# A change to a kernel

A Trainium2 kernel in Tile for eight cores. Each change is traced through the code before it is run; then its result is given, and at the end why.

## The inputs

From the reference program:

~~~python
kernel_name = 'mk_flamingo_gated_d1_seqx_r2_0164e8'
~~~

The reference program's inputs, by name, type and shape, before any split over the cores:

~~~text
x: bfloat16 [4, 2048, 512]
ctx_768: bfloat16 [4, 77, 384]
g_xattn: bfloat16 [1]
g_ffn: bfloat16 [1]
L0_xattn_Wq: bfloat16 [512, 1024]
L0_xattn_Wk: bfloat16 [384, 1024]
L0_xattn_Wv: bfloat16 [384, 1024]
L0_xattn_Wo: bfloat16 [1024, 512]
L0_xattn_bo: bfloat16 [512]
L0_ffn_W: bfloat16 [8, 512, 512]
L0_ffn_b: bfloat16 [8, 512]
L0_ffn_logits: bfloat16 [8]
L0_ffn_u: bfloat16 [8]
~~~

## The kernel

This version passes the check below.

~~~python
import math
from concourse import bass, mybir
from concourse.libnrt import ArmIdentity
from concourse.masks import make_identity
from concourse.kernels.custom_comms.operand import get_peer_info
ACT = mybir.ActivationFunctionType
ALU = mybir.AluOpType
AX = mybir.AxisListType
ENG = mybir.EngineType
BF = mybir.dt.bfloat16
F32 = mybir.dt.float32
U32 = mybir.dt.uint32
H, DH, J = 16, 64, 77
D, CD, ID = 512, 384, 1024
NT = 8
PW = 2 * J
UW = 8 * J
VS = 128 + PW
EPS = 1e-5
SCALE = 0.125
N_ARMS = 128
XG = (2, 2, 4)
HB = 2 * PW
def input_shard_spec():
    return {
        "x": (("core_a", "core_b"), "hbm", None),
        "ctx_768": (("core_a", "core_b"), None, None),
        "L0_xattn_Wq": (None, "hbm"),
        "L0_xattn_Wk": (None, "hbm"),
        "L0_xattn_Wv": (None, "hbm"),
        "L0_xattn_Wo": ("hbm", None),
    }
def _root_table():
    arms = [ArmIdentity(k, n=N_ARMS) for k in range(N_ARMS)]
    return {(a.node_id_4, a.logical): a.pa for a in arms}
def kernel(tc, ins, outs):
    nc = tc.nc
    ins = {k: (v[:] if len(v.shape) == 1 else v[tuple([slice(None)] * len(v.shape))]) for k, v in ins.items()}
    x, ctx = ins["x"], ins["ctx_768"]
    out = outs[0][:, :, :].flatten_outer_dims()
    xin = x.flatten_outer_dims().rearrange("(t p) d -> p t d", p=128)
    roots = _root_table()
    with (
        tc.sbuf_pool(name="const", bufs=1) as cp,
        tc.sbuf_pool(name="stat", bufs=6) as sp,
        tc.sbuf_pool(name="work", bufs=3) as wp,
        tc.psum_pool(name="psS", bufs=2) as psS,
        tc.psum_pool(name="psT", bufs=2) as psT,
        tc.psum_pool(name="psM", bufs=2) as psM,
        tc.collective(replica_groups=[list(range(8))],
                      shared_outs=[(recv := cp.tile([128, 7, NT, D], BF, name="recv"))[:],
                                   (aoth := cp.tile([128, 4, UW + 2], BF, name="aoth"))[:],
                                   (both := cp.tile([128, 5, D], BF, name="both"))[:]], sems=NT + 3) as cc,
        tc.manual_schedule(engines={ENG.PE, ENG.Activation, ENG.DVE, ENG.Pool}),
    ):
        ys = cp.tile([128, NT, D], BF, name="ys")
        x_t = [cp.tile([128, n, D], BF, name=f"xg{i}") for i, n in enumerate(XG)]
        x_sb = [x_t[i][:, j, :] for i, n in enumerate(XG) for j in range(n)]
        ctx_sb = cp.tile([J, CD], BF, name="ctx")
        wk = cp.tile([128, 3, 512], BF, name="wk")
        wq = [cp.tile([128, 4, 256], BF, name=f"wq{i}") for i in range(2)]
        wv = cp.tile([128, 3, 512], BF, name="wv")
        wo = cp.tile([128, 4, D], BF, name="wo")
        wf = cp.tile([128, 4, D], BF, name="wf")
        wfc = cp.tile([128, 4, D], BF, name="wfc")
        bf_bc = cp.tile([128, D], BF, name="bf_bc")
        bo_sb = cp.tile([1, D], BF, name="bo_sb")
        g_sb = cp.tile([128, 2], BF, name="g_sb")
        lu = cp.tile([1, 2, 8], BF, name="lu")
        def xload(i):
            t0 = sum(XG[:i])
            (nc.scalar if i == 2 else nc.sync).dma_start(x_t[i][:], xin[:, t0:t0 + XG[i], :])
        nc.scalar.dma_start(wk[:], ins["L0_xattn_Wk"].rearrange("(c p) n -> p c n", p=128))
        nc.scalar.preload_act_table_set("natural_log_exp_and_others")
        nc.scalar.dma_start(g_sb[:, 0:1], ins["g_xattn"].partition_broadcast(128))
        nc.scalar.dma_start(g_sb[:, 1:2], ins["g_ffn"].partition_broadcast(128))
        nc.scalar.dma_start(lu[:, 0, :], ins["L0_ffn_logits"].unsqueeze(0))
        nc.scalar.dma_start(lu[:, 1, :], ins["L0_ffn_u"].unsqueeze(0))
        nc.sync.dma_start(ctx_sb[:], ctx[0])
        for i in range(2):
            nc.sync.dma_start(wq[i][:], ins["L0_xattn_Wq"].rearrange("(c p) n -> p c n", p=128)
                              [:, :, i * 256:(i + 1) * 256])
        xload(0)
        nc.sync.dma_start(wv[:], ins["L0_xattn_Wv"].rearrange("(c p) n -> p c n", p=128))
        nc.sync.dma_start(bo_sb[:], ins["L0_xattn_bo"].unsqueeze(0))
        nc.sync.dma_start(wo[:], ins["L0_xattn_Wo"].rearrange("(c p) n -> p c n", p=128))
        xload(1)
        ident = cp.tile([128, 128], BF, name="ident")
        make_identity(nc, ident[:])
        kbd = cp.tile([128, 4, PW], BF, name="kbd")
        vz = cp.tile([128, 4 * VS], BF, name="vz")
        bown = cp.tile([128, 5, D], BF, name="bown")
        aown = cp.tile([128, 4, UW + 2], BF, name="aown")
        nc.gpsimd.memset(aown[:, :, UW:UW + 2], 1.0)
        ab, bb = [aown, aoth], [bown, both]
        wqT = cp.tile([128, 4, D], BF, name="wqT")
        xTs = [cp.tile([128, 4, 128], BF, name=f"xT{t}") for t in range(NT)]
        ctxT = cp.tile([128, 3, J], BF, name="ctxT")
        warm = cp.tile([128, 512], BF, name="warm")
        nc.vector.memset(warm[:].bitcast(U32), 0)
        epsb = cp.tile([128, 1], F32, name="epsb")
        nc.vector.memset(epsb[:], EPS)
        lnsc = cp.tile([128, 1], F32, name="lnsc")
        nc.vector.memset(lnsc[:], math.log(SCALE))
        nmean = cp.tile([128, 128], BF, name="nmean")
        nc.vector.memset(nmean[:], -1.0 / D)
        nc.vector.memset(kbd[:].bitcast(U32), 0)
        nc.vector.memset(vz[:].bitcast(U32), 0)
        NP = 4
        pbuf = []
        for i in range(NP):
            pb = cp.tile([128, 5 * 128], BF, name=f"pb{i}")
            nc.vector.memset(pb[:, UW:], 0.0)
            if i % 2 == 0:
                nc.vector.memset(pb[:, UW:UW + 1], 1.0)
            pbuf.append(pb)
        bsel = cp.tile([1, 128], BF, name="bsel")
        nc.vector.memset(bsel[:], 0.0)
        th = cp.tile([128, 2], F32, name="th")
        def gates(step):
            if step == 0:
                nc.scalar.activation(th[:], g_sb[:], ACT.Exp, scale=2.0)
                nc.gpsimd.tensor_scalar(th[:], th[:], 1.0, None, ALU.add)
            else:
                nc.vector.reciprocal(th[:], th[:])
                nc.gpsimd.tensor_scalar(th[:], th[:], -2.0, 1.0, ALU.mult, ALU.add)
                r = UW - 4 * 128
                nc.gpsimd.tensor_copy(bsel[:, r:r + 1], th[0:1, 0:1])
        sel = cp.tile([1, 64], F32, name="sel")
        lmax, lsum, gum, z, mx = sel[:, 0:1], sel[:, 1:2], sel[:, 8:16], sel[:, 16:24], sel[:, 24:32]
        ex = sel[:, 32:40]
        idx = cp.tile([1, 8], U32, name="idx")
        def expert(step):
            if step == 0:
                nc.vector.tensor_reduce(lmax, lu[:, 0, :], AX.X, ALU.max)
                nc.gpsimd.tensor_tensor(z, lu[:, 0, :], lmax.to_broadcast([1, 8]), ALU.subtract)
            elif step == 1:
                nc.scalar.activation(gum, lu[:, 1, :], ACT.Ln)
                nc.scalar.activation(ex, z, ACT.Exp)
                nc.scalar.activation(gum, gum, ACT.Ln, scale=-1.0)
            elif step == 2:
                nc.vector.tensor_reduce(lsum, ex, AX.X, ALU.add)
            elif step == 3:
                nc.scalar.activation(lsum, lsum, ACT.Ln)
                nc.gpsimd.tensor_tensor(z, z, lsum.to_broadcast([1, 8]), ALU.subtract)
                nc.gpsimd.tensor_tensor(z, z, gum, ALU.subtract)
            else:
                nc.vector.max(mx, z)
                nc.vector.max_index(idx[:], mx, z)
                e = nc.sync.value_load(idx[0:1, 0:1], min_val=0, max_val=7)
                nc.sync.dma_start(
                    wf[:], ins["L0_ffn_W"][bass.ds(e, 1), :, :].rearrange("o (c p) n -> p (o c) n", p=128))
                nc.sync.dma_start(
                    bf_bc[:], ins["L0_ffn_b"][bass.ds(e, 1), :].rearrange("o d -> (o d)").partition_broadcast(128))
        def warm_up(n):
            ps = psM.tile([128, 512], F32, tag="M", name="warm_ps")
            for _ in range(n):
                nc.tensor.matmul(ps[:], warm[:, 0:128], warm[:], start=True, stop=True)
        def stats(src, ag):
            st = sp.tile([128, 6], F32, tag="bst", name="bst")
            nc.vector.bn_stats(st[:], src)
            nc.vector.bn_aggr(ag, st[:])
        sx = cp.tile([128, NT], F32, name="sx")
        sxx = cp.tile([128, NT], F32, name="sxx")
        rs1 = cp.tile([128, NT], F32, name="rs1")
        junk = cp.tile([128, D], BF, name="junk")
        def ln1_sq(t):
            nc.scalar.activation(junk[:], x_sb[t], ACT.Square, accum_out=sxx[:, t:t + 1])
        def ln1_mean(t):
            s1 = sx[:, t:t + 1]
            nc.scalar.activation(s1, s_ps[t, 0][:, 1, HB:HB + 1], ACT.Square, scale=1.0 / D)
            nc.gpsimd.tensor_scalar(s1, s1, -1.0, EPS, ALU.mult, ALU.add)
        def ln1_rstd(t):
            rs = rs1[:, t:t + 1]
            nc.scalar.activation(rs, sxx[:, t:t + 1], ACT.Ln, bias=sx[:, t:t + 1], scale=1.0 / D)
            nc.scalar.activation(rs, rs, ACT.Exp, bias=lnsc[:], scale=-0.5)
        xT_ps = {}
        def xT(t):
            xT_ps[t] = psT.tile([128, 5, 128], BF, tag="T", name="xT_ps")
            for k in range(4):
                nc.tensor.transpose(xT_ps[t][:, k, :], x_sb[t][:, k * 128:(k + 1) * 128], ident[:])
        def xT_copy(t, eng=nc.scalar.copy):
            eng(xTs[t][:], xT_ps[t][:, 0:4, :])
        wm = cp.tile([128, 4], F32, name="wm")
        wm_ps = psS.tile([128, 2, 512], F32, tag="S", name="wm_ps")
        def wq_mean(j):
            for i in (2 * j, 2 * j + 1):
                for k in range(4):
                    nc.tensor.matmul(wm_ps[:, j, i:i + 1], wq[j][:, k, (i % 2) * 128:(i % 2 + 1) * 128],
                                     nmean[:, 0:1], start=k == 0, stop=k == 3)
            nc.vector.tensor_copy(wm[:, 2 * j:2 * j + 2], wm_ps[:, j, 2 * j:2 * j + 2])
        def wq_t(i):
            pool, tag = (psT, "T") if i % 2 else (psM, "M")
            ps = pool.tile([128, 5, 128], BF, tag=tag, name="wT_ps")
            for k in range(4):
                nc.tensor.transpose(ps[:, k, :], wq[i // 2][:, k, (i % 2) * 128:(i % 2 + 1) * 128], ident[:])
            dst, src = wqT[:, i, :].rearrange("p (k r) -> p k r", k=4), ps[:, 0:4, :]
            if i % 2:
                nc.scalar.activation(dst, src, ACT.Identity, bias=wm[:, i:i + 1])
            else:
                nc.vector.tensor_scalar(dst, src, wm[:, i:i + 1], None, ALU.add)
        def afold(c):
            if c == 2:
                ps = [psM.tile([128, 512], F32, tag="M", name="a_ps") for _ in range(2)]
            else:
                a2 = psS.tile([128, 2, 512], F32, tag="S", name="a_ps")
                ps = [a2[:, 0, :], a2[:, 1, :]]
            for i in range(4):
                nc.tensor.matmul(ps[i // 2][:, (i % 2) * PW:(i % 2 + 1) * PW],
                                 wqT[:, i, c * 128:(c + 1) * 128], kbd[:, i, :], start=True, stop=True)
            lo = nc.scalar.copy(aown[:, c, 0:HB], ps[0][:, 0:HB])
            hi = nc.vector.tensor_copy(aown[:, c, HB:UW], ps[1][:, 0:HB])
            tc.declare_no_dep(hi.ins, lo.ins, reason="they use different banks and columns")
        def ctx_t():
            ct = psT.tile([128, 5, 128], BF, tag="T", name="cT_ps")
            for k in range(3):
                nc.tensor.transpose(ct[:, k, :J], ctx_sb[:, k * 128:(k + 1) * 128], ident[:J, :J])
            nc.vector.tensor_copy(ctxT[:], ct[:, 0:3, :J])
        def proj(w):
            ps = psT.tile([128, 320], F32, tag="T", name="kv_ps")
            for i in range(4):
                for k in range(3):
                    nc.tensor.matmul(ps[:, i * J:(i + 1) * J], w[:, k, i * 128:(i + 1) * 128],
                                     ctxT[:, k, :], start=k == 0, stop=k == 2)
            return ps[:, 0:4 * J].rearrange("p (i j) -> p i j", i=4)
        def kproj():
            src = proj(wk)
            lo = nc.scalar.copy(kbd[0:64, :, 0:J], src[0:64])
            hi = nc.vector.tensor_copy(kbd[64:128, :, J:PW], src[64:128])
            tc.declare_no_dep(hi.ins, lo.ins, reason="they use different partitions")
        def vproj():
            src = proj(wv)
            dst = vz[:].rearrange("p (i w) -> p i w", w=VS)
            lo = nc.scalar.mul(dst[0:64, :, 0:J], src[0:64], th[0:64, 0:1])
            hi = nc.vector.tensor_scalar(dst[64:128, :, J:PW], src[64:128], th[64:128, 0:1], None, ALU.mult)
            tc.declare_no_dep(hi.ins, lo.ins, reason="they use different partitions")
        def bfold(c):
            pool, tag = (psT, "T") if c % 2 else (psM, "M")
            ps = pool.tile([128, 512], F32, tag=tag, name="b_ps")
            prs = [i for i in (c - 1, c) if 0 <= i < 4]
            for n, i in enumerate(prs):
                w0 = i * 256 + (c - i) * 128
                nc.tensor.matmul(ps[:], vz[:, w0:w0 + 128], wo[:, i, :],
                                 start=n == 0, stop=n == len(prs) - 1 and c < 4)
            if c == 4:
                nc.tensor.matmul(ps[:], bsel[:], bo_sb[:], start=False, stop=True)
            if c % 2:
                nc.vector.tensor_copy(bown[:, c, :], ps[:])
            else:
                nc.scalar.copy(bown[:, c, :], ps[:])
        def swap(dst, src, sem):
            for arm in tc.SwitchCoreId([ENG.Pool], n=N_ARMS):
                pi = get_peer_info(arm.pa, roots[(arm.node_id_4, arm.logical ^ 1)])
                cc.remote_dma(dst[:], src[:], remote_sem=sem, pid=pi.peer_pid,
                              routing_id=pi.peer_routing_id, dma_engine_mask=pi.peer_dma_mask)
                back = get_peer_info(roots[(arm.node_id_4, arm.logical ^ 1)], arm.pa)
                cc.wait_inc(sem, bin(back.peer_dma_mask).count("1"), acquire=[dst[:]])
        s_ps, pes, sms, pbs, pts, o_ps, x2s, x2Ts, x2ps = {}, {}, {}, {}, {}, {}, {}, {}, {}
        def s_mm(t, u):
            ps = s_ps[t, u] = psS.tile([128, 2, 512], F32, tag="S", name="s_ps")
            for k in range(4):
                for b in range(2):
                    n = HB + 1 if (u, b) == (0, 1) else HB
                    nc.tensor.matmul(ps[:, b, 0:n], xTs[t][:, k, :], ab[u][:, k, b * HB:b * HB + n],
                                     start=k == 0, stop=False, skip_group_check=True)
        nms, p_ps = {}, {}
        def s_max(t, u):
            nm = nms[t, u] = sp.tile([128, 8], BF, tag="nm", name="nm")
            sv = s_ps[t, u][:, :, 0:2 * PW]
            nc.vector.tensor_reduce(nm[:], sv.rearrange("p b (h j) -> p b h j", j=J), AX.X, ALU.max,
                                    negate=True)
        def s_sub(t, u):
            for b in range(2):
                nc.tensor.matmul(s_ps[t, u][:, b, 0:2 * PW], ident[:],
                                 nms[t, u][:, 4 * b:4 * b + 4].unsqueeze(2).to_broadcast([128, 4, J]),
                                 start=False, stop=True, skip_group_check=True)
        diffs = {}
        def s_sub_dve(t, u):
            df = diffs[t, u] = wp.tile([128, UW], F32, tag="df", name="df")
            nc.vector.tensor_tensor(df[:].rearrange("p (b h j) -> p b h j", b=2, j=J),
                                    s_ps[t, u][:, :, 0:2 * PW].rearrange("p b (h j) -> p b h j", j=J),
                                    nms[t, u][:].rearrange("p (b h) -> p b h", b=2).unsqueeze(3)
                                    .to_broadcast([128, 2, 4, J]), ALU.add)
        def s_exp(t, u):
            pe = pes[t, u] = wp.tile([128, UW], BF, tag="pe", name="pe")
            if (t, u) in diffs:
                nc.scalar.activation(pe[:], diffs[t, u][:], ACT.Exp, scale=rs1[:, t:t + 1])
                return
            nc.scalar.activation(pe[:].rearrange("p (b n) -> p b n", b=2), s_ps[t, u][:, :, 0:2 * PW],
                                 ACT.Exp, scale=rs1[:, t:t + 1])
        def s_sum(t, u):
            sm = sms[t, u] = sp.tile([128, 8], F32, tag="sm", name="sm")
            nc.vector.tensor_reduce(sm[:], pes[t, u][:].rearrange("p (h j) -> p h j", j=J), AX.X, ALU.add)
        def s_rec(t, u):
            nc.vector.reciprocal(sms[t, u][:], sms[t, u][:])
        def s_norm(t, u):
            pb = pbs[t, u] = pbuf[2 * (t % 2) + u]
            eng = nc.vector if (t, u) == (NT - 1, 1) else nc.gpsimd
            eng.tensor_tensor(pb[:, 0:UW].rearrange("p (h j) -> p h j", j=J),
                                    pes[t, u][:].rearrange("p (h j) -> p h j", j=J),
                                    sms[t, u][:].unsqueeze(2).to_broadcast([128, 8, J]), ALU.mult)
        def p_t(t, u):
            pt = psT.tile([128, 5, 128], BF, tag="T", name="pT_ps")
            for c in range(5):
                nc.tensor.transpose(pt[:, c, :], pbs[t, u][:, c * 128:(c + 1) * 128], ident[:])
            p_ps[t, u] = pt
        def p_copy(t, u):
            pts[t, u] = wp.tile([128, 5, 128], BF, tag="pts", name="pts")
            nc.scalar.copy(pts[t, u][:], p_ps[t, u][:])
        def out_mm(t, u, cs=range(5)):
            if u == 0:
                if t == NT - 1:
                    o_ps[t] = psS.tile([128, 2, 512], F32, tag="S", name="o7_ps")[:, 0, :]
                else:
                    o_ps[t] = psM.tile([128, 512], F32, tag="M", name="o_ps")
            for c in cs:
                nc.tensor.matmul(o_ps[t][:], pts[t, u][:, c, :], bb[u][:, c, :], start=u == 0 and c == 0,
                                 stop=u == 1 and c == 4)
        r2s, x1bs, f_ps = {}, {}, {}
        def resid(t):
            x2s[t] = wp.tile([128, D], BF, tag="x2", name="x1")
            nc.vector.tensor_tensor(x2s[t][:], o_ps[t][:], x_sb[t], ALU.add)
        ag2 = {}
        def ln2_stats(t):
            ag2[t] = sp.tile([128, 2], F32, tag="bag", name="bag")
            stats(x2s[t][:], ag2[t][:])
        def ln2_rstd(t):
            r = r2s[t] = sp.tile([128, 1], F32, tag="rs", name="rs")
            nc.scalar.activation(r[:], ag2[t][:, 1:2], ACT.Ln, bias=epsb[:])
            nc.scalar.activation(r[:], r[:], ACT.Exp, scale=-0.5)
        def add_bias(t):
            x1bs[t] = wp.tile([128, D], F32, tag="x1b", name="x1b")
            nc.gpsimd.tensor_tensor(x1bs[t][:], x2s[t][:], bf_bc[:], ALU.add)
        def x2_t(t):
            x2ps[t] = psT.tile([128, 5, 128], BF, tag="T", name="x2T_ps")
            for k in range(4):
                nc.tensor.transpose(x2ps[t][:, k, :], x2s[t][:, k * 128:(k + 1) * 128], ident[:])
        def x2_copy(t):
            x2Ts[t] = wp.tile([128, 4, 128], BF, tag="x2T", name="x2T")
            nc.scalar.copy(x2Ts[t][:], x2ps[t][:, 0:4, :])
        def ffn_mm(t):
            f_ps[t] = psM.tile([128, 512], F32, tag="M", name="f_ps")
            for k in range(4):
                nc.tensor.matmul(f_ps[t][:], x2Ts[t][:, k, :], wfc[:, k, :], start=k == 0, stop=k == 3)
        def ffn_add(t):
            nc.vector.scalar_tensor_tensor(ys[:, t, :], f_ps[t][:], r2s[t][:, 0:1], x1bs[t][:], ALU.mult, ALU.add)
        rows = out[1024:, :].rearrange("(s t p) d -> p s t d", s=7, t=NT)
        def send(t):
            groups = [(1, 4, cc.sems[t]), (4, 8, cc.sems[NT])] if t == NT - 1 else [(1, 8, cc.sems[t])]
            for arm in tc.SwitchCoreId([ENG.Pool, ENG.SP], n=N_ARMS):
                r = arm.logical % 8
                root = roots[(arm.node_id_4, arm.logical - r)]
                if r:
                    pi = get_peer_info(arm.pa, root)
                    (sem,) = [g[2] for g in groups if g[0] <= r < g[1]]
                    cc.remote_dma(recv[:, r - 1, t, :], ys[:, t, :], remote_sem=sem,
                                  pid=pi.peer_pid, routing_id=pi.peer_routing_id,
                                  dma_engine_mask=pi.peer_dma_mask)
                else:
                    if t == 0:
                        cc.wait_entry_barrier(synchronizes=[recv[:]])
                    nc.sync.dma_start(out[t * 128:(t + 1) * 128, :], ys[:, t, :])
                    for lo, hi, sem in groups:
                        inc = 0
                        for s in range(lo, hi):
                            src = roots[(arm.node_id_4, arm.logical + s)]
                            inc += bin(get_peer_info(src, arm.pa).peer_dma_mask).count("1")
                        cc.wait_inc(sem, inc, acquire=[recv[:, lo - 1:hi - 1, t, :]])
                    for lo, hi, sem in groups:
                        nc.sync.dma_start(rows[:, lo - 1:hi - 1, t, :], recv[:, lo - 1:hi - 1, t, :])
        warm_up(6)
        ctx_t()
        warm_up(1)
        kproj()
        wq_mean(0)
        wq_t(0)
        wq_t(1)
        wq_mean(1)
        wq_t(2)
        wq_t(3)
        xT(0)
        xT_copy(0, nc.vector.tensor_copy)
        gates(0)
        for c in range(4):
            afold(c)
            if c == 2:
                gates(1)
        swap(aoth, aown, cc.sems[NT + 1])
        vproj()
        s_mm(0, 0)
        ln1_sq(0)
        ln1_mean(0)
        ln1_rstd(0)
        xT(1)
        s_max(0, 0)
        xT_copy(1)
        expert(0)
        bfold(0)
        expert(1)
        bfold(1)
        s_sub(0, 0)
        s_exp(0, 0)
        bfold(2)
        expert(2)
        expert(3)
        xload(2)
        bfold(3)
        bfold(4)
        s_sum(0, 0)
        s_rec(0, 0)
        s_norm(0, 0)
        swap(both, bown, cc.sems[NT + 2])
        expert(4)
        s_mm(0, 1)
        s_max(0, 1)
        ln1_sq(1)
        s_mm(1, 0)
        ln1_mean(1)
        p_t(0, 0)
        p_copy(0, 0)
        xT(2)
        s_sub(0, 1)
        s_exp(0, 1)
        xT_copy(2)
        wmean = cp.tile([128, D], BF, name="wmean")
        def wf_mean():
            ps = psM.tile([128, 512], F32, tag="M", name="wf_ps")
            for k in range(4):
                nc.tensor.matmul(ps[:], nmean[:], wf[:, k, :], start=k == 0, stop=k == 3)
            nc.scalar.copy(wmean[:], ps[:])
        def wf_scale():
            nc.vector.tensor_scalar(wf[:], wf[:], th[:, 1:2], None, ALU.mult)
            nc.vector.tensor_scalar(bf_bc[:], bf_bc[:], th[:, 1:2], None, ALU.mult)
        def wf_center():
            for k in range(4):
                nc.vector.tensor_tensor(wfc[:, k, :], wf[:, k, :], wmean[:], ALU.add)
        def do(f, t, *a):
            if 0 <= t < NT:
                f(t, *a)
        def tail(t):
            x1 = x2s[t] = wp.tile([128, D], BF, tag="x2", name="x1")
            xt = x2Ts[t] = wp.tile([128, 4, 128], BF, tag="x2T", name="x2T")
            for b in range(2):
                cols = slice(b * 256, b * 256 + 256)
                nc.vector.tensor_tensor(x1[:, cols], o_ps[t][:, cols], x_sb[t][:, cols], ALU.add)
                ps = psT.tile([128, 5, 128], BF, tag="T", name="x2T_ps")
                for k in (2 * b, 2 * b + 1):
                    nc.tensor.transpose(ps[:, k, :], x1[:, k * 128:(k + 1) * 128], ident[:])
                nc.scalar.copy(xt[:, 2 * b:2 * b + 2, :], ps[:, 2 * b:2 * b + 2, :])
            add_bias(t)
            ln2_stats(t)
            ln2_rstd(t)
            fs = []
            for b in range(2):
                f = psM.tile([128, 512], F32, tag="M", name="f_ps")
                fs.append(f)
            for k in range(4):
                for b in range(2):
                    nc.tensor.matmul(fs[b][:, 0:256], xt[:, k, :], wfc[:, k, b * 256:b * 256 + 256],
                                     start=k == 0, stop=k == 3)
            for b in range(2):
                cols = slice(b * 256, b * 256 + 256)
                nc.vector.scalar_tensor_tensor(ys[:, t, cols], fs[b][:, 0:256], r2s[t][:, 0:1],
                                               x1bs[t][:, cols], ALU.mult, ALU.add)
            send(t)
        for t in range(NT - 1):
            if t:
                s_mm(t + 1, 0)
                ln1_mean(t + 1)
                resid(t - 1)
            s_sum(t, 1)
            s_rec(t, 1)
            s_norm(t, 1)
            if t:
                add_bias(t - 1)
            s_max(t + 1, 0)
            s_sub_dve(t + 1, 0)
            if t == 0:
                wf_scale()
            do(ln2_stats, t - 1)
            out_mm(t, 0)
            ln1_rstd(t + 1)
            do(x2_t, t - 1)
            do(x2_copy, t - 1)
            s_exp(t + 1, 0)
            do(xT, t + 3)
            s_mm(t + 1, 1)
            s_sum(t + 1, 0)
            s_rec(t + 1, 0)
            s_norm(t + 1, 0)
            p_t(t, 1)
            p_copy(t, 1)
            if t == 0:
                wf_mean()
            do(xT_copy, t + 3)
            do(ln1_sq, t + 2)
            do(ln2_rstd, t - 1)
            do(ffn_mm, t - 1)
            s_max(t + 1, 1)
            last = t == NT - 2
            if not last:
                s_sub_dve(t + 1, 1)
            do(ffn_add, t - 1)
            do(send, t - 1)
            if t == 0:
                wf_center()
            out_mm(t, 1, range(3))
            if last:
                s_sub(t + 1, 1)
            out_mm(t, 1, range(3, 5))
            s_exp(t + 1, 1)
            p_t(t + 1, 0)
            p_copy(t + 1, 0)
        t = NT - 1
        resid(t - 1)
        add_bias(t - 1)
        x2_t(t - 1)
        x2_copy(t - 1)
        out_mm(t, 0)
        s_sum(t, 1)
        s_rec(t, 1)
        s_norm(t, 1)
        p_t(t, 1)
        p_copy(t, 1)
        ln2_stats(t - 1)
        ln2_rstd(t - 1)
        ffn_mm(t - 1)
        ffn_add(t - 1)
        send(t - 1)
        out_mm(t, 1)
        tail(t)
~~~

## The check

Each version is built for the chip and then run in the instruction-level simulator with its race detector on. The run must end, and the outputs must be finite and agree with the reference within bounds. A version can fail by a data race, a semaphore race, a deadlock, NaN or inf, wrong values, a read of memory that it has not written, or a refusal by the build. The simulator fills memory that was never written with NaN and refuses most reads of bytes that still belong to an earlier tile. Tile gives a tile its slot at its first write; tiles of one tag take their slots in the order in which the code first writes them, while other ready work may be reordered; a deadlock over slots is found when the kernel is built.

## Change 1, to the kernel above

~~~diff
--- before.py
+++ after.py
@@ -50,7 +50,7 @@
         tc.collective(replica_groups=[list(range(8))],
                       shared_outs=[(recv := cp.tile([128, 7, NT, D], BF, name="recv"))[:],
                                    (aoth := cp.tile([128, 4, UW + 2], BF, name="aoth"))[:],
-                                   (both := cp.tile([128, 5, D], BF, name="both"))[:]], sems=NT + 3) as cc,
+                                   (both := cp.tile([128, 5, D], BF, name="both"))[:]], sems=NT + 4) as cc,
         tc.manual_schedule(engines={ENG.PE, ENG.Activation, ENG.DVE, ENG.Pool}),
     ):
         ys = cp.tile([128, NT, D], BF, name="ys")
@@ -195,10 +195,13 @@
             for k in range(4):
                 nc.tensor.transpose(ps[:, k, :], wq[i // 2][:, k, (i % 2) * 128:(i % 2 + 1) * 128], ident[:])
             dst, src = wqT[:, i, :].rearrange("p (k r) -> p k r", k=4), ps[:, 0:4, :]
-            if i % 2:
-                nc.scalar.activation(dst, src, ACT.Identity, bias=wm[:, i:i + 1])
-            else:
-                nc.vector.tensor_scalar(dst, src, wm[:, i:i + 1], None, ALU.add)
+            na = 0 if i % 2 == 0 else 2 if i == 3 else 4
+            if na:
+                lo = nc.scalar.activation(dst[:, 0:na], src[:, 0:na], ACT.Identity, bias=wm[:, i:i + 1])
+            if na < 4:
+                hi = nc.vector.tensor_scalar(dst[:, na:4], src[:, na:4], wm[:, i:i + 1], None, ALU.add)
+            if i == 3:
+                tc.declare_no_dep(hi.ins, lo.ins, reason="they use different columns")
         def afold(c):
             if c == 2:
                 ps = [psM.tile([128, 512], F32, tag="M", name="a_ps") for _ in range(2)]
@@ -244,7 +247,7 @@
                                  start=n == 0, stop=n == len(prs) - 1 and c < 4)
             if c == 4:
                 nc.tensor.matmul(ps[:], bsel[:], bo_sb[:], start=False, stop=True)
-            if c % 2:
+            if c in (0, 1, 3):
                 nc.vector.tensor_copy(bown[:, c, :], ps[:])
             else:
                 nc.scalar.copy(bown[:, c, :], ps[:])
@@ -311,10 +314,11 @@
             if u == 0:
                 if t == NT - 1:
                     o_ps[t] = psS.tile([128, 2, 512], F32, tag="S", name="o7_ps")[:, 0, :]
+                    nc.tensor.matmul(o_ps[t][:], ident[:], x_sb[t], start=True, stop=False)
                 else:
                     o_ps[t] = psM.tile([128, 512], F32, tag="M", name="o_ps")
             for c in cs:
-                nc.tensor.matmul(o_ps[t][:], pts[t, u][:, c, :], bb[u][:, c, :], start=u == 0 and c == 0,
+                nc.tensor.matmul(o_ps[t][:], pts[t, u][:, c, :], bb[u][:, c, :], start=u == 0 and c == 0 and t < NT - 1,
                                  stop=u == 1 and c == 4)
         r2s, x1bs, f_ps = {}, {}, {}
         def resid(t):
@@ -346,7 +350,7 @@
             nc.vector.scalar_tensor_tensor(ys[:, t, :], f_ps[t][:], r2s[t][:, 0:1], x1bs[t][:], ALU.mult, ALU.add)
         rows = out[1024:, :].rearrange("(s t p) d -> p s t d", s=7, t=NT)
         def send(t):
-            groups = [(1, 4, cc.sems[t]), (4, 8, cc.sems[NT])] if t == NT - 1 else [(1, 8, cc.sems[t])]
+            groups = [(1, 4, cc.sems[t]), (4, 8, cc.sems[t + 2 + t % 2])] if t >= NT - 2 else [(1, 8, cc.sems[t])]
             for arm in tc.SwitchCoreId([ENG.Pool, ENG.SP], n=N_ARMS):
                 r = arm.logical % 8
                 root = roots[(arm.node_id_4, arm.logical - r)]
@@ -396,28 +400,28 @@
         xT_copy(1)
         expert(0)
         bfold(0)
-        expert(1)
         bfold(1)
         s_sub(0, 0)
         s_exp(0, 0)
+        expert(1)
         bfold(2)
-        expert(2)
-        expert(3)
-        xload(2)
-        bfold(3)
-        bfold(4)
         s_sum(0, 0)
         s_rec(0, 0)
         s_norm(0, 0)
-        swap(both, bown, cc.sems[NT + 2])
+        expert(2)
+        expert(3)
+        bfold(3)
+        bfold(4)
+        xload(2)
+        swap(both, bown, cc.sems[NT + 3])
+        s_mm(0, 1)
         expert(4)
-        s_mm(0, 1)
+        p_t(0, 0)
         s_max(0, 1)
+        s_mm(1, 0)
+        p_copy(0, 0)
         ln1_sq(1)
-        s_mm(1, 0)
         ln1_mean(1)
-        p_t(0, 0)
-        p_copy(0, 0)
         xT(2)
         s_sub(0, 1)
         s_exp(0, 1)
@@ -427,13 +431,13 @@
             ps = psM.tile([128, 512], F32, tag="M", name="wf_ps")
             for k in range(4):
                 nc.tensor.matmul(ps[:], nmean[:], wf[:, k, :], start=k == 0, stop=k == 3)
-            nc.scalar.copy(wmean[:], ps[:])
+            nc.scalar.mul(wmean[:], ps[:], th[:, 1:2])
         def wf_scale():
-            nc.vector.tensor_scalar(wf[:], wf[:], th[:, 1:2], None, ALU.mult)
-            nc.vector.tensor_scalar(bf_bc[:], bf_bc[:], th[:, 1:2], None, ALU.mult)
+            nc.vector.tensor_scalar(wfc[:], wf[:], th[:, 1:2], None, ALU.mult)
         def wf_center():
-            for k in range(4):
-                nc.vector.tensor_tensor(wfc[:, k, :], wf[:, k, :], wmean[:], ALU.add)
+            nc.gpsimd.tensor_scalar(bf_bc[:], bf_bc[:], th[:, 1:2], None, ALU.mult)
+            for k in range(4):
+                (nc.gpsimd if k == 3 else nc.vector).tensor_tensor(wfc[:, k, :], wfc[:, k, :], wmean[:], ALU.add)
         def do(f, t, *a):
             if 0 <= t < NT:
                 f(t, *a)
@@ -442,7 +446,12 @@
             xt = x2Ts[t] = wp.tile([128, 4, 128], BF, tag="x2T", name="x2T")
             for b in range(2):
                 cols = slice(b * 256, b * 256 + 256)
-                nc.vector.tensor_tensor(x1[:, cols], o_ps[t][:, cols], x_sb[t][:, cols], ALU.add)
+                if b:
+                    hi = nc.vector.tensor_copy(x1[:, cols], o_ps[t][:, cols])
+                    tc.declare_no_dep(hi.ins, lo.ins, reason="they use different columns")
+                else:
+                    lo = nc.scalar.copy(x1[:, cols], o_ps[t][:, cols])
+            for b in range(2):
                 ps = psT.tile([128, 5, 128], BF, tag="T", name="x2T_ps")
                 for k in (2 * b, 2 * b + 1):
                     nc.tensor.transpose(ps[:, k, :], x1[:, k * 128:(k + 1) * 128], ident[:])
@@ -521,9 +530,9 @@
         s_rec(t, 1)
         s_norm(t, 1)
         p_t(t, 1)
-        p_copy(t, 1)
         ln2_stats(t - 1)
         ln2_rstd(t - 1)
+        p_copy(t, 1)
         ffn_mm(t - 1)
         ffn_add(t - 1)
         send(t - 1)
~~~

### Trace

1. Hunks in order.
   - `sems=NT + 4`: 12 semaphores, indices 0..11.
   - `wq_t`: i=3 is split by `na=2` between ACT (chunks 0:2) and DVE (chunks 2:4). Both read one psT tile, tag T, and write `wqT[:, 3]`, with `declare_no_dep`.
   - `bfold`: c=0 evacuates on DVE instead of ACT.
   - `out_mm`: for t=7 an identity matmul of `x_sb[7]` opens the group.
   - `send`: t=6 and t=7 have two groups each, with sem index `t + 2 + t % 2`.
   - Prologue: `expert`, `bfold`, `s_norm`, `xload(2)`, `swap`, `p_t` and `p_copy` are reordered; the second swap uses `sems[NT + 3]`.
   - `wf_mean`, `wf_scale`, `wf_center`: the gate moves into `wfc` and `wmean`; Pool takes `bf_bc` and chunk 3.
   - `tail`: the residual add becomes two copies out of `o_ps[7]`, ACT and DVE, with `declare_no_dep`.
   - Epilogue: `p_copy(7,1)` moves after `ln2_rstd(6)`.

2. Semaphores. Sends 0..5 use sems[0..5]. Send 6 uses sems[6] for ranks 1..3 and sems[6+2+0]=sems[8] for ranks 4..7. Send 7 uses sems[7] and sems[7+2+1]=sems[10]. The swaps use sems[9] and sems[11]. All are distinct and below 12. The sender's pick `g[0] <= r < g[1]` and the root's sum over `range(lo, hi)` use the same groups, so increments and waits agree.

3. `wq_t`, i=0..2: `na` is 0, 4, 0, so one engine evacuates, as before. For i=3, four transposes fill `ps[:, 0:4, :]` of a [128, 5, 128] BF tile: 1280 bytes per partition, one 2 KiB bank. Then
   `lo = nc.scalar.activation(dst[:, 0:na], src[:, 0:na], ACT.Identity, ...)`
   reads bytes 0..511 on all 128 partitions, and
   `hi = nc.vector.tensor_scalar(dst[:, na:4], src[:, na:4], ...)`
   reads bytes 512..1023 on the same 128 partitions. The destinations are disjoint SBUF columns: 0..255 and 256..511 of `wqT[:, 3]`.

4. Is anything left that orders `hi` and `lo`? Both need PE's transposes of i=3 and `wm[:, 3:4]`, which DVE wrote in `wq_mean(1)`. On ACT, the instruction ahead of `lo` is `wq_t(1)`'s activation. On DVE, the one ahead of `hi` is `wq_t(2)`'s tensor_scalar. The last PE transpose releases both. `tc.declare_no_dep(hi.ins, lo.ins, ...)` takes away the edge between them, and neither consumes the other's output. No third instruction stands between them.

5. Is that harmless because the columns differ and both only read PSUM? The Trainium skill's PSUM page says no two engines may touch the same bank and 32-partition quadrant at once: ACT read with DVE read raises the collision too, at disjoint columns as well, and the colliding reads mostly return wrong data. Here all four quadrants are shared.

6. Compare the older declarations. `kproj` and `vproj` give ACT partitions 0..63 and DVE 64..127: one bank, different quadrants, which is permitted. `afold` gives ACT `ps[0]` and DVE `ps[1]`, which are different banks (two halves of a two-bank tile, or two psM tiles). The new reason, "they use different columns", satisfies neither condition. A bank conflict on `wq_t(3)` therefore stands open.

7. `tail(7)`: `o_ps[7]` is `[:, 0, :]` of a psS tile, 512 fp32, exactly one bank. `lo` on ACT copies columns 0:256 and `hi` on DVE copies 256:512, on 128 partitions each, both released by PE's `out_mm(7, 1)`. The edge is again dropped, so this is a second conflict of the same kind. The SBUF side is sound: `x1`'s slot last held t=4's tile, whose PE reads precede `out_mm(7,1)` on PE, and whose Pool read feeds DVE's `ffn_add(4)`.

8. `out_mm(7, 0)`: the identity matmul has start=True, and the first pts matmul has `start=u == 0 and c == 0 and t < NT - 1`, False for t=7, so it accumulates. The sum is x + attention, and `tail` copies it. Operands are BF in SBUF and the output is 512 fp32 columns: legal and arithmetically right.

9. FFN gate: `wf_scale` writes all of `wfc` from `wf`; `wf_mean` uses the unscaled `wf`, then multiplies by `th[:, 1:2]`. The result g·wf + g·mean equals the old value. `th` is final after `gates(1)`, during afold. `bf_bc` is scaled on Pool in trip 0, before the first `add_bias(0)` in trip 1. Pool touches only SBUF there.

10. Prologue order. ACT runs `s_exp(0,0)` before `expert(1)`, whose `z` comes from `expert(0)` on Pool. DVE's `s_sum(0,0)` needs that exp; its PE feeder `s_sub(0,0)` needs `s_max(0,0)`, already issued. Tag S: wm_ps, afold tiles, s(0,0), s(0,1), then s(1,0), which takes the slot freed by `s_exp(0,0)`, issued earlier. Tag T: bfold(1), bfold(3), p_t(0,0), xT(2); each earlier tile's reader is issued before the slot is needed. Both swaps stay ordered, and `bown` is complete after `bfold(4)`. `s_mm(0,1)` reads `aoth` after the first swap's wait. No cycle appears.

11. Epilogue: `ln2_rstd(6)` on ACT waits for DVE's `ln2_stats(6)`, which needs only `resid(6)`; `p_copy(7,1)` follows and `out_mm(7,1)` comes later. This closes without a cycle.

12. Ranking: the earliest fault is `wq_t(3)`, an unordered ACT/DVE read pair in one PSUM bank and quadrant, released by the same PE event; the `tail` pair repeats it. All the other hunks close. The remaining doubt is whether the check flags two reads of one bank, since the bytes themselves do not overlap. The forecast is a PSUM bank conflict, reported as a race.

Verdict before the run: it fails with a data race (chance of passing: 20 in 100).

### Result

The version failed with a data race.

~~~text
concourse.bass_interp.WorkerRaceCondition: Worker process crashed during simulation: 1 (exit code 1), 2 (exit code 1), 3 (exit code 1), 4 (exit code 1), 5 (exit code 1), 6 (exit code 1), 7 (exit code 1), 8 (exit code 1)
Worker 1 raised bass_rust.PsumBankConflict: PSUM bank conflict (core 0): DVE READ(wT_ps_266) and the earlier Activation READ(wT_ps_266) both use PSUM bank 5, partitions 0-31, and nothing orders them: the earlier instruction is Activation instruction #8 and engine DVE is only synchronized with Activation instructions through #6. Two engines may not access one 2048-byte PSUM bank within the same 32-partition quadrant at the same time, reads included and whether or not their bytes overlap (here partitions 0-127 on Activation and 0-127 on DVE): the bank is one single-ported RAM per partition and t [cut]
Prior Instruction I-271 : ACT Activation wait:S[PE_88]>=54 out=[dt.bfloat16@wqT_160_set+1536:[[2048, 128], [1, 256]]] in=[dt.bfloat16@wT_ps_266_set:[[640, 128], [1, 256]], dt.float32@wm_199_set+3:[[4, 128], [1, 1]], 1, 0] func=ActivationFunctionType.Identity  update:S[Activation_88]++1 layer=timed_kernel
Current Instruction I-272 : DVE TensorScalarPtr wait:S[PE_88]>=54 out=[dt.bfloat16@wqT_160_set+1792:[[2048, 128], [1, 256]]] in=[dt.bfloat16@wT_ps_266_set+256:[[640, 128], [1, 256]], dt.float32@wm_199_set+3:[[4, 128], [1, 1]]] op0=AluOpType.add reverse0=False op1=AluOpType.bypass reverse1=False apply_transpose=False is_tensor_scalar_addr=False is_scalar_tensor_tensor=False is_tensor_tensor_scan=False negate_second_output=False  update:S[DVE_88]++1 layer=timed_kernel
Prior Instruction Traceback:
File "kernel.py", line 384, in tile_ow
~~~

## Trying a fix

Steps 3 to 6 found it: I-271 (Activation #8) and I-272 (DVE) both wait for PE_88 >= 54 and read wT_ps_266 in bank 5; DVE knows Activation only through #6. Step 7's tail pair repeats it. Both same-bank edges must return, so both declarations go.

~~~diff
--- before.py
+++ after.py
@@ -201,6 +201,4 @@
             if na < 4:
                 hi = nc.vector.tensor_scalar(dst[:, na:4], src[:, na:4], wm[:, i:i + 1], None, ALU.add)
-            if i == 3:
-                tc.declare_no_dep(hi.ins, lo.ins, reason="they use different columns")
         def afold(c):
             if c == 2:
@@ -448,6 +446,5 @@
                 cols = slice(b * 256, b * 256 + 256)
                 if b:
-                    hi = nc.vector.tensor_copy(x1[:, cols], o_ps[t][:, cols])
-                    tc.declare_no_dep(hi.ins, lo.ins, reason="they use different columns")
+                    nc.vector.tensor_copy(x1[:, cols], o_ps[t][:, cols])
                 else:
                     lo = nc.scalar.copy(x1[:, cols], o_ps[t][:, cols])
~~~

Tile serializes two engines on one bank, so each DVE half now waits for its ACT half while the split itself stays. Neither ACT instruction needs the DVE half behind it, so no cycle arises, and no tile, slot or semaphore is added. The other declarations use different banks or quadrants. The remaining risk is a fault later in the run that the early stop hid, in the reordered prologue or the gate arithmetic. Chance of passing: 88 in 100.

The patched version passed the check.

The run confirms that, with both declarations gone, the check passes to the end, so the bank conflict is cured; the patched version was not run on a chip. The splits between ACT and DVE stay, but the intended overlap of the two reads is given up in `wq_t(3)` and in `tail(7)`. Keeping it would need the halves in different banks or in different 32-partition quadrants. Neither removal was tested alone.

## Why change 1 failed

The deciding rule is in the message and in the Trainium skill's PSUM page: two engines may not use one bank and 32-partition quadrant at once, even for two reads of different bytes. Before the change one engine read each of these tiles.

A chip's results would be at risk if the two reads overlap in time, as the common release makes likely: that page measured `PSUM_COLLISION` and wrong data for ScalarE and VectorE reads.

The trace in hindsight. The forecast was right. Step 5 decided it, on the ground laid by steps 3 and 4. Step 6 rightly set the older declarations apart by quadrant or bank. Step 12's doubt whether two reads of one bank are flagged is settled: "reads included and whether or not their bytes overlap". Step 7's second conflict was not reached by the failing run; the patched version removes its declaration too, and passes.

To carry over. When one PSUM evacuation is split between ACT and DVE and the edge between them is declared away, check that the two reads lie in different banks or different 32-partition quadrants; different columns of one bank are not enough.
